# Lambda-layer residual block with group norm, convolutions and softmax keys

A Trainium2 kernel in raw Bass, and a series of changes to it. Each change is traced through the code, then its result is given.

The kernel walks over images in a loop that every engine runs on its own queue, and ordering between engines comes from counted semaphores. In `lam` the tensor engine builds position weights `w1` to `w5` in `ring[0]` and `ring[1]` and sums them against V in the banks of `ring[2]` and `ring[3]`, while the vector engine takes the statistics of the next image from X. In the `MIX` list the front of the next image, the output tiles of the current one and the `w0` weights for the next are interleaved over the four ring places; `take` waits until the prior holder of a place has been moved out. Output tiles go two ways: seven are finished by the vector engine, and nine pass from the vector engine through `relu_half` on the scalar engine to `add_x` on the GPSIMD engine. The sync queue loads X, Q and V, shuffles the sums through DRAM and stores the outputs.

## The inputs

The reference program's inputs, by name, type and shape:

~~~text
x: float32 [32, 512, 64, 64]
L0_conv_conv1_w: float32 [128, 512]
L0_conv_bn1_g: float32 [128]
L0_conv_bn1_b: float32 [128]
L0_conv_bn1_m: float32 [128]
L0_conv_bn1_v: float32 [128]
L0_conv_q_w: float32 [64, 128]
L0_conv_bnq_g: float32 [64]
L0_conv_bnq_b: float32 [64]
L0_conv_bnq_m: float32 [64]
L0_conv_bnq_v: float32 [64]
L0_conv_k_w: float32 [16, 128]
L0_conv_v_w: float32 [32, 128]
L0_conv_bnv_g: float32 [32]
L0_conv_bnv_b: float32 [32]
L0_conv_bnv_m: float32 [32]
L0_conv_bnv_v: float32 [32]
L0_conv_emb: float32 [16, 15, 15]
L0_conv_bn2_g: float32 [128]
L0_conv_bn2_b: float32 [128]
L0_conv_bn2_m: float32 [128]
L0_conv_bn2_v: float32 [128]
L0_conv_conv3_w: float32 [512, 128]
L0_conv_bn3_g: float32 [512]
L0_conv_bn3_b: float32 [512]
L0_conv_bn3_m: float32 [512]
L0_conv_bn3_v: float32 [512]
~~~

## The kernel

This version passes the check below. Parts that the changes do not touch are left out, as marked.

~~~python
from contextlib import ExitStack
import concourse.bass as bass
from concourse.bass import OrderedEngineSet
from concourse import mybir
F32 = mybir.dt.float32
BF16 = mybir.dt.bfloat16
ALU = mybir.AluOpType
ACT = mybir.ActivationFunctionType
AX_X = mybir.AxisListType.X
P = 128
EPS = 1e-5
GROUPS = 32
R = 15
PAD = (R - 1) // 2
CHUNK = 1024
HALF = 512
NPART = 3
SPLIT = [(0, 0), (0, 1), (0, 2), (1, 0), (1, 1), (2, 0)]
NG = len(SPLIT)
BLK = 8
WROWS = 21
WCOLS = 22
TROWS = 6 * WROWS
UNITS = 6
TILE_OF = [0, 1, 2, 1, 2, 3]
HALF_OF = [0, 0, 0, 1, 1, 1]
VSLOT = [0, 1, 2, 0]
NS = 8
GUARD = 8
BY_DVE = {0: (3, 5), 1: (1, 3, 5), 2: (1, 3), 3: (3,), 4: (3,), 5: (1, 3, 5, 7)}
ACT_SLOTS = [(u, s) for u in range(UNITS) for s in range(NS) if s not in BY_DVE[u]]
DVE_SLOTS = [(u, s) for u in range(UNITS) for s in range(NS) if s in BY_DVE[u]]
STATS_AT = {1: (0, 0, 0, 0, 2, 2, 2, 2), 2: (1, 1, 1, 2, 1, 1, 2, 1), 3: (2, 2, 2, 2, 2, 2, 2, 0)}
VEC_TILES = [0, 2, 3, 6, 9, 12, 15]
POOL_TILES = [n for n in range(16) if n not in VEC_TILES]
NVEC, NPOOL = len(VEC_TILES), len(POOL_TILES)
HEAD = 1
def front_only():
    return ["gm", "gv", "c0", "nb", "c1", "q0", "k0", "c2", "q1", "k1", "c3", "q2", "k2", "q3", "k3", "cl", "cp"]
def lead_names():
    return ["w0.0", "w0.1", "w0.2", "w0.3", "r0", "r1", "w0.4", "w0.5", "w0.6", "w0.7"]
def mix_names():
    order = ["c0", "nb", "c1", "q0", "k0", "o0.0", "o0.1", "c2", "q1", "k1", "o0.2", "o0.3", "c3", "q2", "k2", "q3", "k3",
             "o1.0", "o1.1", "o1.2", "o1.3", "cl", "o2.0", "cp", "o2.1", "o2.2", "w0.0", "o2.3", "w0.1"]
    lead = lead_names()[2:]
    for t in range(4):
        order += [f"o3.{t}", lead[2 * t], lead[2 * t + 1]]
    return order
def lam_names():
    return [f"w{u}.{s}" for u in range(1, UNITS) for s in range(NS)]
def placed(order, first=0):
    out, n = {}, first
    for name in order:
        if name[0] == "w":
            out[name] = int(name[3:]) % 2
        elif name[0] == "r":
            out[name] = int(name[1])
        elif name in ("gm", "gv"):
            out[name] = 1
        elif name.startswith("o3") or name in ("o2.2", "o2.3"):
            out[name] = 2 + int(name[3:]) % 2
        elif name == "cp":
            out[name] = out["cl"]
        else:
            out[name] = n % 4
            n += 1
    return out
def lambda_block(nc, x, w1, bn1, wq, bnq, wk, wv, bnv, emb, bn2, w3, bn3, out):
    B, C, H, W = x.shape
    N = H * W
    CT = C // P
    MID = w1.shape[0]
    QC = wq.shape[0]
    DK = wk.shape[0]
    DV = wv.shape[0]
    HEADS = QC // DK
    KV = DV + DK
    NCH = N // CHUNK
    NXB = W // BLK
    NYB = H // BLK
    XM = 10
    WPAD = W + 2 * PAD
    PT = N // P
    CPG = C // GROUPS
    KG = DK * NG
    ROW = NYB * DV
    PIX = BLK * BLK
    assert MID == P and HEADS * DV == P and DV == 32 and NCH == 4 and CT == 4 and HEADS == 4 and PIX == 64
    xv = x.rearrange("b (c p) h w -> b p c (h w)", p=P)
    ov = out.rearrange("b (c p) h w -> b p c (h w)", p=P)
    ctx = ExitStack()
    with ctx:
        def sb(name, shape, dt=F32):
            return ctx.enter_context(nc.sbuf_tensor(name, shape, dt))
        def sem(name):
            return ctx.enter_context(nc.semaphore(name))
        X = sb("X", [P, NCH, CT, CHUNK])
        region = sb("region", [P, 2 * 8192])
        Qt = sb("Qt", [P, HEADS * N], BF16)
        V = sb("V", [P, 3, NXB, ROW])
        S = sb("S", [P, HEADS, HALF])
# ... lines 102 to 134 left out
        qD = nc.dram_tensor("q_parts", (QC, NPART, N), BF16, kind="Internal").ap()
        vD = nc.dram_tensor("v_windows", (WPAD, WROWS, ROW), F32, kind="Internal").ap()
        hD = nc.dram_tensor("lambda_sums", (2, NCH, DV, HEADS, HALF), F32, kind="Internal").ap()
        vR = nc.dram_tensor("v_rest", (WPAD, ROW), F32, kind="Internal").ap()
        Q = Qt[0:KG, :].rearrange("p (hc n b) -> p hc n b", hc=HEADS * NCH, n=PIX)
# ... lines 140 to 149 left out
        T = [S[:, 0:2, :].rearrange("p h n -> p (h n)"), S[:, 2:4, :].rearrange("p h n -> p (h n)"), h1[:, 0, :], h1[:, 1, :]]
# ... lines 151 to 163 left out
        RR = R * R
# ... lines 165 to 168 left out
        ring = [ctx.enter_context(nc.psum_tensor(f"ring{i}", [P, CHUNK], F32)) for i in range(4)]
        def bank_of(k):
            return ring[2 + k // 2][:, (k % 2) * HALF:(k % 2 + 1) * HALF]
# ... lines 172 to 180 left out
        setup_zero = sem("setup_zero")
        w_full = sem("w_full")
        rem_full = sem("rem_full")
        gm_full = sem("gm_full")
# ... lines 185 to 212 left out
        soft_ready = sem("soft_ready")
        cl_ready = sem("cl_ready")
        clp_ready = sem("clp_ready")
        stats_ready = sem("stats_ready")
        gmean_ready = sem("gmean_ready")
        gve_ready = sem("gve_ready")
        gvar_ready = sem("gvar_ready")
        sqrt_done = sem("sqrt_done")
        w1e_ready = sem("w1e_ready")
        nb1_ready = sem("nb1_ready")
        whole_sum = sem("whole_sum")
        out_ready = sem("out_ready")
        half_sum = sem("half_sum")
        half_relu = sem("half_relu")
        pool_out = sem("pool_out")
        dve_link = sem("dve_link")
        x_in = [sem(f"x_in{j}") for j in range(NCH)]
        res_in = [sem(f"res_in{j}") for j in range(NCH)]
        out_done = [sem(f"out_done{j}") for j in range(NCH)]
        q_out = [sem(f"q_out{j}") for j in range(NCH)]
        q_in = [sem(f"q_in{j}") for j in range(NCH)]
        v_out = sem("v_out")
        v_in = [sem(f"v_in{t}") for t in range(4)]
        vrem_in = sem("vrem_in")
        h_out = [sem(f"h_out{i}") for i in range(2)]
        h_in = [sem(f"h_in{i}") for i in range(2)]
        PRO = front_only() + lead_names()
        LAM = lam_names()[:-4] + ["gm"] + lam_names()[-4:-2] + ["gv"] + lam_names()[-2:]
        LAM_END = lam_names()
        MIX = mix_names()
        END = [f"o{n // 4}.{n % 4}" for n in range(16)]
        AT_PRO = placed(PRO)
        AT_MIX = placed(MIX)
        AT_LAM = placed(LAM)
        AT_LAM_END = placed(LAM_END)
        AT_END = {name: n % 4 for n, name in enumerate(END)}
        def moved(name, im):
            if name[0] == "w":
                at = (int(name[1]), int(name[3:]))
                if at in ACT_SLOTS:
                    return [(w_by_act, im * len(ACT_SLOTS) + ACT_SLOTS.index(at) + 1)]
                return [(w_by_dve, im * len(DVE_SLOTS) + DVE_SLOTS.index(at) + 1)]
            if name == "acc2":
                return [(sum_by_act, im * 4 + 3), (sum_by_dve, im * 4 + 3)]
            if name == "acc3":
                return [(sum_by_act, im * 4 + 4), (sum_by_dve, im * 4 + 4)]
            if name[0] == "o":
                n = int(name[1]) * CT + int(name[3:])
                if n in POOL_TILES:
                    return [(half_sum, im * NPOOL + HEAD + POOL_TILES.index(n) + 1)]
                return [(out_ready, im * NVEC + HEAD + VEC_TILES.index(n) + 1)]
            if name in ("gm", "gv", "nb", "r0", "r1", "cl", "cp"):
                s = {"gm": gmean_ready, "gv": gvar_ready, "nb": nb1_ready, "r0": rem_by_act, "r1": rem_by_dve,
                     "cl": cl_ready, "cp": clp_ready}[name]
                return [(s, im + 1)]
            return [({"c": h1_ready, "q": r1_ready, "k": vs_ready}[name[0]], im * NCH + int(name[1]) + 1)]
        def prior(order, at, before):
            holds, out = dict(before), {}
            for name in order:
                out[name] = holds.get(at[name])
                holds[at[name]] = name
            return out
        LAST_LEAD = {0: "w0.6", 1: "w0.7"}
        BEFORE_PRO = prior(PRO, AT_PRO, {})
        BEFORE_LAM = prior(LAM, AT_LAM, LAST_LEAD)
        BEFORE_LAM_END = prior(LAM_END, AT_LAM_END, LAST_LEAD)
        BEFORE_MIX = prior(MIX, AT_MIX, {0: "w5.6", 1: "w5.7", 2: "acc2", 3: "acc3"})
        BEFORE_END = prior(END, AT_END, {0: "w5.6", 1: "w5.7", 2: "acc2", 3: "acc3"})
        def image_of(name, b):
            if name[0] in "oa" or (name[0] == "w" and name[1] != "0"):
                return b
            return b + 1
        def image_lam(name, b):
            return b + 1 if name in ("gm", "gv") else b
        block = ctx.enter_context(nc.Block())
        @block.sync
        def _(sp):
            def load_x(im, j):
                sp.dma_start(X[:, j, :, :], xv[im, :, :, j * CHUNK:(j + 1) * CHUNK]).then_inc(x_in[j], 16)
            def reload(b, j):
                sp.dma_start(X[:, j, :, :], xv[b, :, :, j * CHUNK:(j + 1) * CHUNK]).then_inc(res_in[j], 16)
            def store_q(im, j):
                sp.wait_ge(qparts_ready, im * NCH + j + 1)
                cols = slice(j * CHUNK, (j + 1) * CHUNK)
                sp.dma_start(qD[:, 0, cols], q0[:, cols]).then_inc(q_out[j], 16)
                sp.dma_start(qD[:, 1:NPART, cols], q12[:, :, cols]).then_inc(q_out[j], 16)
            def load_q(im, j):
                sp.wait_ge(q_out[j], im * 32 + 32)
                for g, (a, _e) in enumerate(SPLIT):
                    dst = bass.AP(Qt, g * (HEADS * N) + j * CHUNK, [[NG * HEADS * N, DK], [N, HEADS], [1, CHUNK]])
                    sp.dma_start(dst, qD[:, a, j * CHUNK:(j + 1) * CHUNK].rearrange("(h k) n -> k h n", k=DK))\
                        .then_inc(q_in[j], 16)
            def store_v(im):
                sp.wait_ge(vpad_ready, im * 3 + 3)
                sp.wait_ge(vx_ready, im * (3 * NCH) + 3 * NCH)
                for a, n in ((0, 8), (8, 8), (16, 5)):
                    sp.dma_start(vD[PAD:PAD + W, a:a + n, :],
                                 vX[:, 0:n, a // BLK:a // BLK + NYB, :].rearrange("x r m v -> x r (m v)"))\
                        .then_inc(v_out, 16)
                sp.dma_start(vR[PAD:PAD + W, :], vX[:, 5, 2:2 + NYB, :].rearrange("x m v -> x (m v)"))\
                    .then_inc(v_out, 16)
            def load_v(im):
                sp.wait_ge(v_out, im * 64 + 64)
                for t in range(3):
                    src = bass.AP(vD.tensor, t * TROWS * ROW, [[ROW, P], [BLK * WROWS * ROW, NXB], [1, ROW]])
                    sp.dma_start(V[:, t, :, :], src).then_inc(v_in[t], 16)
                sp.dma_start(Vrem, bass.AP(vR.tensor, 0, [[ROW, WCOLS], [BLK * ROW, NXB], [1, ROW]])).then_inc(vrem_in, 16)
            def load_v3(b):
                sp.wait_ge(first_done, b + 1)
                for p0, n, col in ((0, 84, 18), (84, 42, 4)):
                    src = bass.AP(vD.tensor, col * WROWS * ROW, [[ROW, n], [BLK * WROWS * ROW, NXB], [1, ROW]])
                    sp.dma_start(V[p0:p0 + n, 0, :, :], src).then_inc(v_in[3], 16)
            def shuffle(b, i):
                sp.wait_ge(sum_by_act, b * 4 + 2 * i + 2)
                sp.wait_ge(sum_by_dve, b * 4 + 2 * i + 2)
                sp.dma_start(hD[i].rearrange("c v h n -> (c v) (h n)"), S[:, :, :].rearrange("p h n -> p (h n)"))\
                    .then_inc(h_out[i], 16)
                sp.wait_ge(h_out[i], b * 16 + 16)
                for h in range(HEADS):
                    sp.dma_start(h2[h * DV:(h + 1) * DV, :, i, :], hD[i, :, :, h, :].rearrange("c v n -> v c n"))\
                        .then_inc(h_in[i], 16)
            def store_out(b, n):
                j, t = divmod(n, CT)
                if n in POOL_TILES:
                    sp.wait_ge(pool_out, b * NPOOL + HEAD + POOL_TILES.index(n) + 1)
                else:
                    sp.wait_ge(out_ready, b * NVEC + HEAD + VEC_TILES.index(n) + 1)
                sp.dma_start(ov[b, :, t, j * CHUNK:(j + 1) * CHUNK], X[:, j, t, :]).then_inc(out_done[j], 16)
            for j in range(NCH):
                sp.sem_inc(out_done[j], HEAD)
                load_x(0, j)
            sp.dma_start(w1r, w1).then_inc(setup_in, 16)
# ... lines 345 to 348 left out
            emb_at = o - 2 * 128 - 2 * RR
            for g in range(NG):
                dst = bass.AP(region, g * 16384 + emb_at, [[NG * 16384, DK], [1, RR]])
                sp.dma_start(dst, emb.rearrange("k a b -> k (a b)")).then_inc(setup_in, 16)
            sp.wait_ge(setup_pool, 1)
            for n, (bn, size) in enumerate([(bn1, MID), (bn2, P), (bnq, QC), (bnv, DV)]):
                for a in range(4):
                    sp.dma_start(par[0:size, a, n:n + 1],
# ... lines 357 to 364 left out
            sp.wait_ge(setup_zero, 1)
            for x0 in (0, PAD + W):
                for a in range(0, WROWS, BLK):
                    n = min(BLK, WROWS - a)
                    sp.dma_start(vD[x0:x0 + PAD, a:a + n, :],
                                 vX[0:PAD, 0:n, 0:NYB, :].rearrange("x r m v -> x r (m v)")).then_inc(setup_vd, 16)
                sp.dma_start(vR[x0:x0 + PAD, :], vX[0:PAD, 0, 0:NYB, :].rearrange("x m v -> x (m v)"))\
                    .then_inc(setup_vd, 16)
            sp.wait_ge(setup_vd, 8 * 16)
            for j in range(NCH):
                store_q(0, j)
                load_q(0, j)
            store_v(0)
            load_v(0)
            def lam(b, last):
                if not last:
                    for j in range(NCH):
                        sp.wait_ge(out_done[j], b * (16 * CT) + HEAD)
                        load_x(b + 1, j)
                load_v3(b)
                shuffle(b, 0)
                shuffle(b, 1)
            with nc.Fori(0, B - 1, engines=OrderedEngineSet([sp.engine]), hint_back_edge=True,
                         head_slot={sp.engine: 0}) as b:
                lam(b, False)
                store_q(b + 1, 0)
                load_q(b + 1, 0)
                store_out(b, 0)
                store_out(b, 1)
                store_q(b + 1, 1)
                load_q(b + 1, 1)
                store_out(b, 2)
                store_q(b + 1, 2)
                store_out(b, 3)
                store_q(b + 1, 3)
                load_q(b + 1, 2)
                store_v(b + 1)
                for n in range(4, 7):
                    store_out(b, n)
                load_v(b + 1)
                for n in range(7, 16):
                    store_out(b, n)
            e = B - 1
            for j in range(NCH):
                sp.wait_ge(out_done[j], e * (16 * CT) + HEAD)
                reload(e, j)
            lam(e, True)
            for n in range(16):
                store_out(e, n)
            for j in range(NCH):
                sp.wait_ge(out_done[j], B * 16 * CT + HEAD)
        N_SETUP_IN = 16 * (5 + NG + 16 + 4 * CT)
        @block.tensor
        def _(pe):
            def take(at, before, name, image, b):
                last = before[name]
                if last is not None:
                    for s, value in moved(last, image(last, b)):
                        pe.wait_ge(s, value)
                return ring[at[name]]
            def taps(u, xo, yo):
                v = int(yo == BLK - 1)
                if TILE_OF[u] == 3:
                    return E3[:, v, xo - 4, GUARD - yo:GUARD - yo + TROWS]
                e0 = GUARD + (6 * TILE_OF[u] - xo + 3) * WROWS - yo
                return Ep[:, v, e0:e0 + TROWS]
            def weights(dst, u, s):
                for i in range(4):
                    pix = 4 * s + i
                    xo, yo = 4 * HALF_OF[u] + pix // BLK, pix % BLK
                    last = nc.tensor.matmul(dst[0:TROWS, i * 256:(i + 1) * 256], taps(u, xo, yo),
                                            Q[:, :, xo * BLK + yo, :], start=(i % 2 == 0), stop=True,
                                            skip_group_check=True)
                last.then_inc(w_full, 1)
            def weights_rest(dst, half):
                for i in range(4):
# ... lines 441 to 445 left out
            def front(name, dst, im):
                kind, j = name[0], int(name[1])
                if kind == "c":
                    for hh in range(2):
                        for c in range(CT):
                            last = nc.tensor.matmul(dst[:, hh * HALF:(hh + 1) * HALF], w1e[:, c, :],
                                                    X[:, j, c, hh * HALF:(hh + 1) * HALF],
                                                    start=(c == 0), stop=(c == CT - 1))
                    last.then_inc(c_full, 1)
                elif kind == "q":
                    pe.wait_ge(h1_ready, im * NCH + j + 1)
                    for hh in range(2):
                        last = nc.tensor.matmul(dst[0:QC, hh * HALF:(hh + 1) * HALF], wqT[:, :],
                                                h1[:, j % 2, hh * HALF:(hh + 1) * HALF], start=True, stop=True)
                    last.then_inc(q_full, 1)
                else:
                    for i in range(CHUNK // P):
                        last = nc.tensor.matmul(dst[:, i * KV:(i + 1) * KV], h1[:, j % 2, i * P:(i + 1) * P],
                                                wkvT[:, :], start=True, stop=True)
                    last.then_inc(k_full, 1)
# ... lines 466 to 483 left out
            def wait_for(name, im):
# ... lines 485 to 496 left out
                elif name == "w0.0":
                    for j in range(NCH):
                        pe.wait_ge(q_in[j], im * (16 * NG) + 16 * NG)
            def conv3(name, dst):
                j, t = int(name[1]), int(name[3:])
# ... lines 502 to 536 left out
            def lam(b, with_next):
                before = BEFORE_LAM if with_next else BEFORE_LAM_END
                for u in range(UNITS):
                    t = TILE_OF[u]
                    for i in range(4):
                        if u < UNITS - 1:
                            for s in (2 * i, 2 * i + 1):
                                name = f"w{u + 1}.{s}"
                                weights(take(AT_LAM, before, name, image_lam, b), u + 1, s)
                        if i == 0:
                            if u == 0:
                                pe.wait_ge(half_sum, b * NPOOL + HEAD)
                                pe.wait_ge(out_ready, b * NVEC + HEAD)
                                pe.wait_ge(clp_ready, b + 1)
                            if u == 3:
                                pe.wait_ge(sum_by_act, b * 4 + 2)
                                pe.wait_ge(sum_by_dve, b * 4 + 2)
                            if u in (0, 3):
                                content(HALF_OF[u])
                            if u == 1:
                                pe.wait_ge(vrem_in, b * 16 + 16)
                                pe.wait_ge(rem_by_act, b + 1)
                                pe.wait_ge(rem_by_dve, b + 1)
                            if u < 3:
                                pe.wait_ge(v_in[t], b * 16 + 16)
                            elif t == 3:
                                pe.wait_ge(v_in[3], b * 32 + 32)
                            pe.wait_ge(w_by_act, b * len(ACT_SLOTS) + sum(a[0] <= u for a in ACT_SLOTS))
                            pe.wait_ge(w_by_dve, b * len(DVE_SLOTS) + sum(a[0] <= u for a in DVE_SLOTS))
                        for g in range(4 * i, 4 * i + 4):
                            for c in range(NCH):
                                yb, xb = 2 * c + g // 8, g % 8
                                last = nc.tensor.matmul(bank_of(i)[c * DV:(c + 1) * DV, (g % 4) * P:(g % 4 + 1) * P],
                                                        V[0:TROWS, VSLOT[t], xb, yb * DV:(yb + 1) * DV],
                                                        Wt[0:TROWS, u % 2, :, c * 16 + g, :],
                                                        start=False, stop=(u % 3 == 2), skip_group_check=True)
                        if u % 3 == 1:
                            rest(HALF_OF[u], i)
                        if u % 3 == 2:
                            last.then_inc(sum_full, 1)
                        elif u == 0 and i == 3:
                            last.then_inc(first_done, 1)
                        if with_next and (u, i) == (UNITS - 2, 1):
                            step(AT_LAM, before, "gm", image_lam, b)
                        if with_next and (u, i) == (UNITS - 2, 2):
                            step(AT_LAM, before, "gv", image_lam, b)
# ... lines 583 to 593 left out
            def at_image(name, b):
                return b
# ... lines 596 to 613 left out
        def move_rest(engine_copy, at, half):
            src = ring[at][96:96 + WCOLS, :].rearrange("p (n hb) -> p hb n", n=4)
            return engine_copy(Wrem[:, half, :, :, :].rearrange("p h b n -> p (h b) n"), src)
# ... lines 617 to 621 left out
        def _(act):
            def bn2_relu(b, j):
                if j == 0:
                    for i in range(2):
                        act.wait_ge(h_in[i], b * 64 + 64)
                part = h2[:, j, :, :].rearrange("p u n -> p (u n)")
                nc.scalar.activation(part, part, ACT.Relu, bias=pbi[:, 1:2], scale=psc[:, 1:2]).then_inc(h2_ready, 1)
            def softmax_exp(im, j):
                cols = slice(j * (CHUNK // P), (j + 1) * (CHUNK // P))
                act.wait_ge(kmax_done, im * NCH + j + 1)
                nc.scalar.activation(kS[:, cols, :], kS[:, cols, :], ACT.Exp).then_inc(kexp_done, 1)
            def spread_v(im, j):
                act.wait_ge(vs_ready, im * NCH + j + 1)
                a = 2 * j
                even = vS[0:W, :, :].rearrange("p (a i) v -> p i a v", i=4)
# ... lines 637 to 640 left out
            def relu_half(b, n):
                i = POOL_TILES.index(n)
                act.wait_ge(half_sum, b * NPOOL + HEAD + i + 1)
                nc.scalar.activation(T[i % 4], T[i % 4], ACT.Relu,
                                     bias=bcur[:, n % CT:n % CT + 1]).then_inc(half_relu, 1)
            def slot(at, im, u, s):
                act.wait_ge(w_full, im * (UNITS * NS) + u * NS + s + 1)
                move_weights(nc.scalar.copy, at, u, s).then_inc(w_by_act, 1)
            def sums(b, half, k):
                act.wait_ge(sum_full, b * 8 + half * 4 + k + 1)
                if k == 0:
                    if half == 0:
                        act.wait_ge(pool_out, b * NPOOL + HEAD)
                    else:
                        act.wait_ge(h_out[0], b * 16 + 16)
                move_sums(nc.scalar.copy, k).then_inc(sum_by_act, 1)
            def lam(b, with_next):
                act.wait_ge(v_out, b * 64 + 64)
                act.wait_ge(pool_out, b * NPOOL + HEAD)
                if with_next:
                    nc.scalar.activation(early[:, :], gvar[:, :], ACT.Sqrt)
                for u in range(UNITS):
                    if u < UNITS - 1:
                        for s in range(NS):
                            if (u + 1, s) in ACT_SLOTS:
                                slot(AT_LAM[f"w{u + 1}.{s}"], b, u + 1, s)
                            if u == 2 and s == 4:
                                sums(b, 0, 0)
                            if u == 2 and s == 7:
                                sums(b, 0, 2)
                            if with_next and (u, s) == (UNITS - 2, 6):
                                sqrt_of_var(b + 1)
                    else:
                        sums(b, 1, 0)
                        sums(b, 1, 2)
            def front(name, at, im, with_reload):
                kind, j = name[0], int(name[1])
                src = ring[at[name]]
                if kind == "c":
                    if j == 0:
                        act.wait_ge(nb1_ready, im + 1)
                    if j >= 2:
                        act.wait_ge(k_full, im * NCH + j - 1)
                    act.wait_ge(c_full, im * NCH + j + 1)
                    nc.scalar.activation(h1[:, j % 2, :], src[:, :], ACT.Relu, bias=nb1[:, 0:1]).then_inc(h1_ready, 1)
                    if with_reload:
                        act.dma_start(X[:, j, :, :], xv[im - 1, :, :, j * CHUNK:(j + 1) * CHUNK]).then_inc(res_in[j], 16)
                elif kind == "q":
                    act.wait_ge(q_full, im * NCH + j + 1)
                    for yb in range(2):
                        psum = src[0:QC, yb * HALF:(yb + 1) * HALF].rearrange("p (y b x) -> p x y b", y=BLK, x=BLK)
                        dst = q0[:, j * CHUNK:(j + 1) * CHUNK].rearrange("p (x y u b) -> p u x y b", x=BLK, y=BLK, u=2)
                        last = nc.scalar.activation(dst[:, yb, :, :, :], psum, ACT.Identity, bias=pbi[0:QC, 2:3])
                    last.then_inc(qh_ready, 1)
                else:
                    act.wait_ge(r1_ready, im * NCH + j + 1)
                    nc.scalar.copy(q12[:, 0, j * CHUNK:(j + 1) * CHUNK], r1[:, j % 2, :]).then_inc(qm_done, 1)
                    spread_v(im, j)
                    softmax_exp(im, j)
            def lead(name, at, im):
                if name[0] == "r":
                    if name == "r0":
                        act.wait_ge(rem_full, im * 2 + 1)
                        move_rest(nc.scalar.copy, at[name], 0).then_inc(rem_by_act, 1)
                elif (0, int(name[3:])) in ACT_SLOTS:
                    slot(at[name], im, 0, int(name[3:]))
            def load_q(im, j):
                act.wait_ge(q_out[j], im * 32 + 32)
                for g, (a, _e) in enumerate(SPLIT):
                    dst = bass.AP(Qt, g * (HEADS * N) + j * CHUNK, [[NG * HEADS * N, DK], [N, HEADS], [1, CHUNK]])
                    act.dma_start(dst, qD[:, a, j * CHUNK:(j + 1) * CHUNK].rearrange("(h k) n -> k h n", k=DK))\
                        .then_inc(q_in[j], 16)
            def keys_out(at, im):
                act.wait_ge(cl_full, im + 1)
                nc.scalar.copy(clS, ring[at["cl"]][96:96 + DK, 0:DV]).then_inc(cl_ready, 1)
            def sqrt_of_var(im):
                act.wait_ge(gvar_ready, im + 1)
                nc.scalar.activation(rstd[:, :], gvar[:, :], ACT.Sqrt).then_inc(sqrt_done, 1)
            act.wait_ge(setup_dve, 1)
            nc.scalar.activation(psc[:, :], par[:, 3, :], ACT.Sqrt).then_inc(setup_act, 1)
            sqrt_of_var(0)
            act.wait_ge(setup_vd, 8 * 16)
            for name in PRO:
                if name[0] in "wr":
                    lead(name, AT_PRO, 0)
                elif name == "cl":
                    keys_out(AT_PRO, 0)
                elif name[0] in "cqk" and name[1] in "0123":
                    front(name, AT_PRO, 0, False)
            with nc.Fori(0, B - 1, engines=OrderedEngineSet([act.engine]), hint_back_edge=True,
                         head_slot={act.engine: 0}) as b:
                lam(b, True)
                late = []
                for name in MIX:
                    if name[0] in "wr":
                        lead(name, AT_MIX, b + 1)
                    elif name == "cl":
                        keys_out(AT_MIX, b + 1)
                        load_q(b + 1, NCH - 1)
                    elif name[0] in "cqk" and name[1] in "0123":
                        front(name, AT_MIX, b + 1, True)
                    for n in late:
                        relu_half(b, n)
                    late = []
                    if name == "c0":
                        bn2_relu(b, 0)
                        bn2_relu(b, 1)
                    if name == "k0":
                        bn2_relu(b, 2)
                        bn2_relu(b, 3)
                    if name[0] == "o" and int(name[1]) * CT + int(name[3:]) in POOL_TILES:
                        late.append(int(name[1]) * CT + int(name[3:]))
                assert not late
            lam(B - 1, False)
            for j in range(NCH):
                bn2_relu(B - 1, j)
            for n in POOL_TILES:
                relu_half(B - 1, n)
        @block.vector
        def _(dve):
            class Chain:
                def __init__(self, base):
                    self.base, self.n = base, 0
# ... lines 764 to 773 left out
            def stats_part(im, n):
                j, hh, c = n // 8, n // 4 % 2, n % 4
                if n % 8 == 0:
                    dve.wait_ge(x_in[j], im * 16 + 16)
                return nc.vector.bn_stats(st[:, c, 2 * j + hh, :], X[:, j, c, hh * HALF:(hh + 1) * HALF])
            def gn_aggregate(chain, last, im):
                chain(last)
# ... lines 781 to 791 left out
            def gn_var(at, im):
                dve.wait_ge(gv_full, im + 1)
                nc.vector.tensor_scalar(gvar[:, :], ring[at["gv"]][:, 0:CT], EPS, None, ALU.add).then_inc(gvar_ready, 1)
# ... lines 795 to 803 left out
            def gn_bias(at, im):
                dve.wait_ge(nb_full, im + 1)
                nc.vector.tensor_tensor(nb1[:, :], pbi[:, 0:1], ring[at["nb"]][:, 0:1], ALU.subtract).then_inc(nb1_ready, 1)
            def keep_for_output(chain):
                chain(nc.vector.tensor_copy(rcur[:, :], rstd[:, :]))
                chain(nc.vector.tensor_scalar(r1cur[:, :], rstd[:, :], 1.0, None, ALU.add))
                chain(nc.vector.tensor_copy(bcur[:, :], bnew[:, :]))
            def slot(at, im, u, s):
                dve.wait_ge(w_full, im * (UNITS * NS) + u * NS + s + 1)
                move_weights(nc.vector.tensor_copy, at, u, s).then_inc(w_by_dve, 1)
            def sums(b, half, k):
                dve.wait_ge(sum_full, b * 8 + half * 4 + k + 1)
                if k == 1:
                    if half == 0:
                        dve.wait_ge(pool_out, b * NPOOL + HEAD)
                    else:
                        dve.wait_ge(h_out[0], b * 16 + 16)
                move_sums(nc.vector.tensor_copy, k).then_inc(sum_by_dve, 1)
            def lam(chain, b, with_next):
                n = 0
                dve.wait_ge(v_out, b * 64 + 64)
                dve.wait_ge(pool_out, b * NPOOL + HEAD)
                for u in range(UNITS):
                    if u < UNITS - 1:
                        for s in range(NS):
                            if (u + 1, s) in DVE_SLOTS:
                                slot(AT_LAM[f"w{u + 1}.{s}"], b, u + 1, s)
                            if with_next and (u, s) == (UNITS - 2, 3):
                                gn_mean(chain, AT_LAM, b + 1)
                            if with_next and (u, s) == (UNITS - 2, 5):
                                gn_var(AT_LAM, b + 1)
                            if u == 2 and s == 6:
                                sums(b, 0, 1)
                            if u == 3 and s == 0:
                                sums(b, 0, 3)
                            if with_next and u in STATS_AT:
                                for _ in range(STATS_AT[u][s]):
                                    last = stats_part(b + 1, n)
                                    n += 1
                                    if n == 8 * NCH:
                                        gn_aggregate(chain, last, b + 1)
                    else:
                        if with_next:
                            assert n == 8 * NCH
                            gn_rstd(chain, b + 1)
                        sums(b, 1, 1)
                        sums(b, 1, 3)
            def k_chunk(j):
                n = CHUNK // P
                k, m = kS[:, j * n:(j + 1) * n, :], kst[:, j * n:(j + 1) * n]
                return k, m, m.unsqueeze(2).to_broadcast([P, n, DK])
# ... lines 855 to 897 left out
            def output(chain, name, at, b):
# ... lines 899 to 904 left out
                if n in POOL_TILES:
                    i = POOL_TILES.index(n)
                    if i >= 4:
                        dve.wait_ge(pool_out, b * NPOOL + HEAD + i - 3)
                    elif i < 2:
                        dve.wait_ge(h_out[1], b * 16 + 16)
                    nc.vector.scalar_tensor_tensor(T[i % 4], X[:, j, t, :], rcur[:, t:t + 1],
                                                   src[:, :], ALU.mult, ALU.add).then_inc(half_sum, 1)
                else:
# ... lines 914 to 917 left out
                    nc.vector.scalar_tensor_tensor(X[:, j, t, :], src[:, :], bcur[:, t:t + 1], X[:, j, t, :],
                                                   ALU.add, ALU.max).then_inc(out_ready, 1)
            def lead(name, at, im):
                if name == "w0.0":
                    dve.wait_ge(vx_ready, im * (3 * NCH) + 3 * NCH)
                if name[0] == "r":
                    if name == "r1":
                        dve.wait_ge(rem_full, im * 2 + 2)
                        move_rest(nc.vector.tensor_copy, at[name], 1).then_inc(rem_by_dve, 1)
                elif (0, int(name[3:])) in DVE_SLOTS:
                    slot(at[name], im, 0, int(name[3:]))
            def mixed(chain, order, at, b, im):
                for name in order:
                    if name[0] in "wr":
                        lead(name, at, im)
                    elif name[0] == "o":
                        output(chain, name, at, b)
                    elif name == "nb":
                        gn_bias(at, im)
                    elif name == "cp":
                        content(chain, name, at, im)
                    elif name[0] in "qk":
                        front(chain, name, at, im)
                        if name == "k3":
                            softmax_sum(chain, im, NCH - 1)
# ... lines 943 to 987 left out
            nc.vector.tensor_copy(wqT[:, :], ring[1][:, 0:QC])
            nc.vector.tensor_copy(wkvT[:, :], ring[1][:, QC:QC + KV])
            chain(nc.vector.tensor_copy(vbias[:, :], ring[1][:, P:P + DV]))
            for n in range(8 * NCH):
                last = stats_part(0, n)
            gn_aggregate(chain, last, 0)
            gn_mean(chain, AT_PRO, 0)
            gn_var(AT_PRO, 0)
            gn_rstd(chain, 0)
            mixed(chain, PRO, AT_PRO, 0, 0)
            keep_for_output(chain)
            pre = chain.n
            LOOP_LINKS = 37
            with nc.Fori(0, B - 1, engines=OrderedEngineSet([dve.engine]), hint_back_edge=True,
                         head_slot={dve.engine: 0}) as b:
                chain = Chain(b * LOOP_LINKS + pre)
                lam(chain, b, True)
                mixed(chain, MIX, AT_MIX, b, b + 1)
                dve.wait_ge(half_relu, b * NPOOL + NPOOL)
                keep_for_output(chain)
                assert chain.n == LOOP_LINKS, chain.n
            chain = Chain((B - 1) * LOOP_LINKS + pre)
            lam(chain, B - 1, False)
            mixed(chain, END, AT_END, B - 1, B)
        @block.gpsimd
        def _(pool):
            nc.gpsimd.memset(par[:, :, :], 1.0).then_inc(setup_pool, 1)
            nc.gpsimd.memset(ident, 0.0).then_inc(setup_pool, 1)
            pool.wait_ge(setup_pool, 2)
            nc.gpsimd.affine_select(out=ident, in_=ident, compare_op=ALU.not_equal, fill=1.0, base=0,
                                    pattern=[[-1, P]], channel_multiplier=1).then_inc(setup_pool, 1)
            nc.gpsimd.memset(six, 0.0).then_inc(setup_gp, 1)
            n = 1
            for i in range(2):
                for gg in range(NG):
                    if SPLIT[gg][1] > i:
                        pool.wait_ge(setup_gp, n)
                        nc.gpsimd.memset(six[:, i, gg:gg + 1], -1.0).then_inc(setup_gp, 1)
# ... lines 1026 to 1029 left out
            nc.gpsimd.affine_select(out=rep0, in_=rep0, compare_op=ALU.not_equal, fill=1.0, base=0,
                                    pattern=[[-1, DK], [0, NG]], channel_multiplier=1).then_inc(setup_gp, 1)
            nc.gpsimd.memset(grp[:, :], 1.0 / CPG).then_inc(setup_gp, 1)
            n += 2
# ... lines 1034 to 1041 left out
            def pad_v(im, after, value):
                pool.wait_ge(after, value)
                pool.wait_ge(pool_out, im * NPOOL + HEAD)
                pool.sem_inc(vpad_turn, 1)
                nc.gpsimd.memset(vX[:, 0:7, 0, :], 0.0).then_inc(vpad_ready, 1)
                nc.gpsimd.memset(vX[:, 7, 8, :], 0.0).then_inc(vpad_ready, 1)
                nc.gpsimd.memset(vX[:, 0:6, 9, :], 0.0).then_inc(vpad_ready, 1)
            def split_q(im, j):
                cols = slice(j * CHUNK, (j + 1) * CHUNK)
                pool.wait_ge(qm_done, im * NCH + j + 1)
                nc.gpsimd.tensor_tensor(q12[:, 1, cols], r1[:, j % 2, :], q12[:, 0, cols], ALU.subtract)\
                    .then_inc(qparts_ready, 1)
            def add_x(b, n):
                j, t = divmod(n, CT)
                i = POOL_TILES.index(n)
                pool.wait_ge(half_relu, b * NPOOL + i + 1)
                nc.gpsimd.tensor_tensor(X[:, j, t, :], X[:, j, t, :], T[i % 4], ALU.add).then_inc(pool_out, 1)
            def mixed(b):
                last, outs = "v", 0
                for name in MIX:
                    if name[0] == "k":
                        if last == "v":
                            pool.wait_ge(vpad_ready, b * 3 + 6)
                        elif last == "o":
                            pool.wait_ge(pool_out, b * NPOOL + HEAD + outs)
                        split_q(b + 1, int(name[1]))
                        last = "k"
                    elif name[0] == "o" and int(name[1]) * CT + int(name[3:]) in POOL_TILES:
                        if last == "k":
                            pool.wait_ge(qparts_ready, (b + 1) * NCH + splits)
                        elif last == "v":
                            pool.wait_ge(vpad_ready, b * 3 + 6)
                        add_x(b, int(name[1]) * CT + int(name[3:]))
                        last, outs = "o", outs + 1
                    if name[0] == "k":
                        splits = int(name[1]) + 1
# ... lines 1078 to 1089 left out
_IN = ["x"] + ["L0_conv_" + n for n in (
    "conv1_w bn1_g bn1_b bn1_m bn1_v q_w bnq_g bnq_b bnq_m bnq_v k_w v_w bnv_g bnv_b bnv_m bnv_v emb "
    "bn2_g bn2_b bn2_m bn2_v conv3_w bn3_g bn3_b bn3_m bn3_v").split()]
def kernel(**inputs):
# ... lines 1094 to 1098 left out
    for name in _IN:
        a = np.ascontiguousarray(inputs[name])
        arrays[name + "_dram"] = a
        ap[name.replace("L0_conv_", "")] = nc.dram_tensor(name + "_dram", a.shape, mybir.dt.from_np(a.dtype),
                                                          kind="ExternalInput").ap()
    out = nc.dram_tensor("out_dram", inputs["x"].shape, F32, kind="ExternalOutput").ap()
# ... lines 1105 to 1110 left out
~~~

## The check

Each version is built for the chip and then run in the instruction-level simulator with its race detector on. The run must end, and the outputs must be finite and agree with the reference within bounds. A version can fail by a data race (a PSUM bank conflict among them), a semaphore race, a deadlock, NaN or inf, wrong values, a read of memory that it has not written, or a refusal by the build. The simulator fills memory that was never written with NaN and refuses most reads of bytes that still belong to an earlier tile.

## Change 1, to the kernel above

~~~diff
--- before.py
+++ after.py
@@ -27,7 +27,7 @@
 VSLOT = [0, 1, 2, 0]
 NS = 8
 GUARD = 8
-BY_DVE = {0: (3, 5), 1: (1, 3, 5), 2: (1, 3), 3: (3,), 4: (3,), 5: (1, 3, 5, 7)}
+BY_DVE = {0: (5, 7), 1: (1, 3, 5), 2: (1, 3), 3: (3,), 4: (3,), 5: (1, 3, 5, 7)}
 ACT_SLOTS = [(u, s) for u in range(UNITS) for s in range(NS) if s not in BY_DVE[u]]
 DVE_SLOTS = [(u, s) for u in range(UNITS) for s in range(NS) if s in BY_DVE[u]]
 STATS_AT = {1: (0, 0, 0, 0, 2, 2, 2, 2), 2: (1, 1, 1, 2, 1, 1, 2, 1), 3: (2, 2, 2, 2, 2, 2, 2, 0)}
@@ -38,14 +38,14 @@
 def front_only():
     return ["gm", "gv", "c0", "nb", "c1", "q0", "k0", "c2", "q1", "k1", "c3", "q2", "k2", "q3", "k3", "cl", "cp"]
 def lead_names():
-    return ["w0.0", "w0.1", "w0.2", "w0.3", "r0", "r1", "w0.4", "w0.5", "w0.6", "w0.7"]
+    return [f"w0.{s}" for s in range(NS)] + ["r0", "r1"]
 def mix_names():
     order = ["c0", "nb", "c1", "q0", "k0", "o0.0", "o0.1", "c2", "q1", "k1", "o0.2", "o0.3", "c3", "q2", "k2", "q3", "k3",
-             "o1.0", "o1.1", "o1.2", "o1.3", "cl", "o2.0", "cp", "o2.1", "o2.2", "w0.0", "o2.3", "w0.1"]
-    lead = lead_names()[2:]
+             "o1.0", "o1.1", "o1.2", "o1.3", "cl", "o2.0", "cp", "o2.1", "o2.2", "o2.3"]
+    lead = lead_names()
     for t in range(4):
-        order += [f"o3.{t}", lead[2 * t], lead[2 * t + 1]]
-    return order
+        order += [f"o3.{t}", lead[t]]
+    return order + lead[4:]
 def lam_names():
     return [f"w{u}.{s}" for u in range(1, UNITS) for s in range(NS)]
 def placed(order, first=0):
@@ -57,7 +57,7 @@
             out[name] = int(name[1])
         elif name in ("gm", "gv"):
             out[name] = 1
-        elif name.startswith("o3") or name in ("o2.2", "o2.3"):
+        elif name.startswith("o3"):
             out[name] = 2 + int(name[3:]) % 2
         elif name == "cp":
             out[name] = out["cl"]
@@ -272,7 +272,7 @@
                 out[name] = holds.get(at[name])
                 holds[at[name]] = name
             return out
-        LAST_LEAD = {0: "w0.6", 1: "w0.7"}
+        LAST_LEAD = {0: "r0", 1: "r1"}
         BEFORE_PRO = prior(PRO, AT_PRO, {})
         BEFORE_LAM = prior(LAM, AT_LAM, LAST_LEAD)
         BEFORE_LAM_END = prior(LAM_END, AT_LAM_END, LAST_LEAD)
@@ -398,11 +398,12 @@
                 store_out(b, 3)
                 store_q(b + 1, 3)
                 load_q(b + 1, 2)
+                load_q(b + 1, 3)
                 store_v(b + 1)
-                for n in range(4, 7):
+                for n in range(4, 8):
                     store_out(b, n)
                 load_v(b + 1)
-                for n in range(7, 16):
+                for n in range(8, 16):
                     store_out(b, n)
             e = B - 1
             for j in range(NCH):
@@ -704,12 +705,6 @@
                         move_rest(nc.scalar.copy, at[name], 0).then_inc(rem_by_act, 1)
                 elif (0, int(name[3:])) in ACT_SLOTS:
                     slot(at[name], im, 0, int(name[3:]))
-            def load_q(im, j):
-                act.wait_ge(q_out[j], im * 32 + 32)
-                for g, (a, _e) in enumerate(SPLIT):
-                    dst = bass.AP(Qt, g * (HEADS * N) + j * CHUNK, [[NG * HEADS * N, DK], [N, HEADS], [1, CHUNK]])
-                    act.dma_start(dst, qD[:, a, j * CHUNK:(j + 1) * CHUNK].rearrange("(h k) n -> k h n", k=DK))\
-                        .then_inc(q_in[j], 16)
             def keys_out(at, im):
                 act.wait_ge(cl_full, im + 1)
                 nc.scalar.copy(clS, ring[at["cl"]][96:96 + DK, 0:DV]).then_inc(cl_ready, 1)
@@ -736,7 +731,6 @@
                         lead(name, AT_MIX, b + 1)
                     elif name == "cl":
                         keys_out(AT_MIX, b + 1)
-                        load_q(b + 1, NCH - 1)
                     elif name[0] in "cqk" and name[1] in "0123":
                         front(name, AT_MIX, b + 1, True)
                     for n in late:
@@ -1003,7 +997,6 @@
                 chain = Chain(b * LOOP_LINKS + pre)
                 lam(chain, b, True)
                 mixed(chain, MIX, AT_MIX, b, b + 1)
-                dve.wait_ge(half_relu, b * NPOOL + NPOOL)
                 keep_for_output(chain)
                 assert chain.n == LOOP_LINKS, chain.n
             chain = Chain((B - 1) * LOOP_LINKS + pre)
~~~

The change reorders the `w0` and `r0`/`r1` leads, puts `o2.2` and `o2.3` in other ring places, moves two `w0` slots between engines, issues the last `load_q` from the sync queue, and drops the vector engine's `half_relu` wait. Two things are to be checked: whether each `relu_half` has read `bcur` before `keep_for_output` rewrites it, and whether `LAST_LEAD` names the last holders of `ring[0]` and `ring[1]`.

The last GPSIMD-finished tile is 14, `o3.2`, and the new `MIX` ends `o3.2`, `w0.2`, `o3.3`, `w0.3`, then `w0.4` to `w0.7`, `r0`, `r1`. `late` is served after the next name, so the scalar engine issues `relu_half(b, 14)` behind slot `w0.2` and ahead of slot `w0.3`. On `ring[1]` the holder before `w0.5` is `w0.3`, so `take` holds `w0.5` until `w_by_act` counts `w0.3`. With `BY_DVE[0]` at `(5, 7)` the vector engine awaits `w0.5` through `w_full` at `(b + 1) * 48 + 6`, and `keep_for_output` comes later on that queue. The scalar queue is strict FIFO (the Trainium skill, PSUM — Partial Sum Buffer), so a counted `w0.3` puts all nine reads of `bcur` before the rewrite.

`placed` sends even `w0` slots and `r0` to 0, odd slots and `r1` to 1. `PRO` and `MIX` both end with `r0`, `r1`, the names in `LAST_LEAD`. `w1.0` and `w1.1` therefore wait for `rem_by_act` and `rem_by_dve` at `b + 1`, and `lead` increments each once per image.

Verdict: it passes the check.

Result: the version passed the check.

## Change 2, to the kernel above

~~~diff
--- before.py
+++ after.py
@@ -31,6 +31,7 @@
 ACT_SLOTS = [(u, s) for u in range(UNITS) for s in range(NS) if s not in BY_DVE[u]]
 DVE_SLOTS = [(u, s) for u in range(UNITS) for s in range(NS) if s in BY_DVE[u]]
 STATS_AT = {1: (0, 0, 0, 0, 2, 2, 2, 2), 2: (1, 1, 1, 2, 1, 1, 2, 1), 3: (2, 2, 2, 2, 2, 2, 2, 0)}
+X_AFTER = [0, 8, 14, 20]
 VEC_TILES = [0, 2, 3, 6, 9, 12, 15]
 POOL_TILES = [n for n in range(16) if n not in VEC_TILES]
 NVEC, NPOOL = len(VEC_TILES), len(POOL_TILES)
@@ -228,6 +229,7 @@
         dve_link = sem("dve_link")
         x_in = [sem(f"x_in{j}") for j in range(NCH)]
         res_in = [sem(f"res_in{j}") for j in range(NCH)]
+        x_turn = sem("x_turn")
         out_done = [sem(f"out_done{j}") for j in range(NCH)]
         q_out = [sem(f"q_out{j}") for j in range(NCH)]
         q_in = [sem(f"q_in{j}") for j in range(NCH)]
@@ -380,8 +382,15 @@
                 if not last:
                     for j in range(NCH):
                         sp.wait_ge(out_done[j], b * (16 * CT) + HEAD)
+                        if j:
+                            sp.sem_inc(x_turn, 1)
+                            sp.wait_ge(w_full, b * (UNITS * NS) + NS + X_AFTER[j])
+                            sp.sem_inc(x_turn, 1)
                         load_x(b + 1, j)
-                load_v3(b)
+                        if j == 1:
+                            load_v3(b)
+                else:
+                    load_v3(b)
                 shuffle(b, 0)
                 shuffle(b, 1)
             with nc.Fori(0, B - 1, engines=OrderedEngineSet([sp.engine]), hint_back_edge=True,
@@ -1003,7 +1012,6 @@
                 chain = Chain(b * LOOP_LINKS + pre)
                 lam(chain, b, True)
                 mixed(chain, MIX, AT_MIX, b, b + 1)
-                dve.wait_ge(half_relu, b * NPOOL + NPOOL)
                 keep_for_output(chain)
                 assert chain.n == LOOP_LINKS, chain.n
             chain = Chain((B - 1) * LOOP_LINKS + pre)
~~~

The change spaces the sync queue's loads of the next image by `w_full` counts, issues `load_v3` after the second load, and removes the `half_relu` wait before `keep_for_output`. Two things are to be checked: whether every `w_full` count awaited in `lam` can be reached without a later sync-queue transfer, and whether every `relu_half` has read `bcur` before `keep_for_output` overwrites it.

The awaited counts are `b * 48` plus 16, 22 and 28, which are `w1.7`, `w2.5` and `w3.3`. The tensor engine issues them in steps `u` 0, 1 and 2, whose V waits are `v_in[0]` to `v_in[2]`, filled by the earlier `load_v`. `v_in[3]` is awaited only at `u` 5, and `sums` awaits `h_out[0]` in the second half. `stats_part` reaches `x_in[1]`, `x_in[2]` and `x_in[3]` after the vector slots that these counts need. The first place holds.

`relu_half` reads `bcur` on the scalar engine. In `MIX` the names `o3.1`, `r0` put `relu_half(b, 13)` directly behind the scalar copy for `r0`, and `relu_half(b, 14)` comes behind slot `w0.4`. The vector engine's later waits include `pool_out` at `b * 9 + 6`, covering five relus, and `w_full` for `w0.5`. Before that `w_full`, `take` passes `rem_by_act` for `w0.4` and `rem_by_dve` for `w0.5`; `o3.3` is released by `half_sum`, a vector count.

With the vector engine's `half_relu` wait gone, the copy of `bnew` into `bcur` is ordered after `r0` and no further. It races with tile 13's relu, the eighth of nine.

Verdict: it fails with a data race.

Result: the version failed with a data race.

~~~text
RaceCondition: Single-core race (core 0)
WRITE(bcur) without proper synchronization with prior op READ(bcur) which is Activation instruction #136, but this WRITE is only synchronized with Activation instructions through #135.
Prior Instruction I-3179 : ACT Activation wait:S[half_sum]>=R[Activation_tmp_3176] out=[dt.float32@region_set+9216:[[16384, 128], [1, 1024]]] in=[dt.float32@region_set+9216:[[16384, 128], [1, 1024]], dt.float32@bcur_set+1:[[4, 128], [1, 1]], 1, 0] func=ActivationFunctionType.Relu  update:S[half_relu]++1
Current Instruction I-4035 : DVE TensorCopy wait:S[dve_link]>=R[DVE_tmp_4032] out=[dt.float32@bcur_set:[[4, 128], [1, 4]]] in=[dt.float32@bnew_set:[[4, 128], [1, 4]]]  update:S[dve_link]++1
~~~

## Change 3, on top of change 1

~~~diff
--- before.py
+++ after.py
@@ -31,6 +31,7 @@
 ACT_SLOTS = [(u, s) for u in range(UNITS) for s in range(NS) if s not in BY_DVE[u]]
 DVE_SLOTS = [(u, s) for u in range(UNITS) for s in range(NS) if s in BY_DVE[u]]
 STATS_AT = {1: (0, 0, 0, 0, 2, 2, 2, 2), 2: (1, 1, 1, 2, 1, 1, 2, 1), 3: (2, 2, 2, 2, 2, 2, 2, 0)}
+X_AFTER = [0, 8, 14, 20]
 VEC_TILES = [0, 2, 3, 6, 9, 12, 15]
 POOL_TILES = [n for n in range(16) if n not in VEC_TILES]
 NVEC, NPOOL = len(VEC_TILES), len(POOL_TILES)
@@ -228,6 +229,7 @@
         dve_link = sem("dve_link")
         x_in = [sem(f"x_in{j}") for j in range(NCH)]
         res_in = [sem(f"res_in{j}") for j in range(NCH)]
+        x_turn = sem("x_turn")
         out_done = [sem(f"out_done{j}") for j in range(NCH)]
         q_out = [sem(f"q_out{j}") for j in range(NCH)]
         q_in = [sem(f"q_in{j}") for j in range(NCH)]
@@ -380,8 +382,15 @@
                 if not last:
                     for j in range(NCH):
                         sp.wait_ge(out_done[j], b * (16 * CT) + HEAD)
+                        if j:
+                            sp.sem_inc(x_turn, 1)
+                            sp.wait_ge(w_full, b * (UNITS * NS) + NS + X_AFTER[j])
+                            sp.sem_inc(x_turn, 1)
                         load_x(b + 1, j)
-                load_v3(b)
+                        if j == 1:
+                            load_v3(b)
+                else:
+                    load_v3(b)
                 shuffle(b, 0)
                 shuffle(b, 1)
             with nc.Fori(0, B - 1, engines=OrderedEngineSet([sp.engine]), hint_back_edge=True,
~~~

The change makes the sync queue's `load_x` for the second to fourth chunks of the next image wait for `w_full` counts from `X_AFTER`, and issues `load_v3` after the second chunk. Two things are to be checked: whether `w_full` can reach each awaited count while `stats_part` waits on `x_in`, and whether `load_v3` is issued without waiting on work that needs `v_in[3]`.

`X_AFTER` plus `NS` gives waits at `b * 48` plus 16, 22 and 28, the counts after `w1.7`, `w2.5` and `w3.3`. The vector engine first awaits `x_in[1]` at part 8, in step `u` 2 at slot 0, when all its `w1` and `w2` slots are moved. It awaits `x_in[2]` at part 16, `u` 2 slot 6, and `x_in[3]` at part 24, `u` 3 slot 3. `w2.5` needs `ring[1]` from `w2.3`, a vector slot of step 1; `w3.3` needs it from `w3.1`, a scalar slot. Each count is thus reached before the vector engine can stop on the load that the count releases.

`load_v3` now stands behind the wait for `w1.7` and its own `first_done` at `b + 1`. Both come from step 0: `w1.7` is issued at `i` 3, and `first_done` rises with the last matmul of the same `i`. Step 0 awaits `v_in[0]`. `v_in[3]` at `b * 32 + 32` is awaited only where `t == 3`, at `u` 5, and the two transfers of 16 supply it. `first_done` also ends step 0's reads of `V` slot 0, which `load_v3` overwrites.

Verdict: it passes the check.

Result: the version passed the check.

## Change 4, to the kernel above

~~~diff
--- before.py
+++ after.py
@@ -31,6 +31,7 @@
 ACT_SLOTS = [(u, s) for u in range(UNITS) for s in range(NS) if s not in BY_DVE[u]]
 DVE_SLOTS = [(u, s) for u in range(UNITS) for s in range(NS) if s in BY_DVE[u]]
 STATS_AT = {1: (0, 0, 0, 0, 2, 2, 2, 2), 2: (1, 1, 1, 2, 1, 1, 2, 1), 3: (2, 2, 2, 2, 2, 2, 2, 0)}
+X_AFTER = [0, 8, 14, 20]
 VEC_TILES = [0, 2, 3, 6, 9, 12, 15]
 POOL_TILES = [n for n in range(16) if n not in VEC_TILES]
 NVEC, NPOOL = len(VEC_TILES), len(POOL_TILES)
@@ -228,6 +229,7 @@
         dve_link = sem("dve_link")
         x_in = [sem(f"x_in{j}") for j in range(NCH)]
         res_in = [sem(f"res_in{j}") for j in range(NCH)]
+        x_turn = sem("x_turn")
         out_done = [sem(f"out_done{j}") for j in range(NCH)]
         q_out = [sem(f"q_out{j}") for j in range(NCH)]
         q_in = [sem(f"q_in{j}") for j in range(NCH)]
@@ -380,8 +382,15 @@
                 if not last:
                     for j in range(NCH):
                         sp.wait_ge(out_done[j], b * (16 * CT) + HEAD)
+                        if j:
+                            sp.sem_inc(x_turn, 1)
+                            sp.wait_ge(w_full, b * (UNITS * NS) + NS + X_AFTER[j])
+                            sp.sem_inc(x_turn, 1)
                         load_x(b + 1, j)
-                load_v3(b)
+                        if j == 1:
+                            load_v3(b)
+                else:
+                    load_v3(b)
                 shuffle(b, 0)
                 shuffle(b, 1)
             with nc.Fori(0, B - 1, engines=OrderedEngineSet([sp.engine]), hint_back_edge=True,
@@ -736,7 +745,6 @@
                         lead(name, AT_MIX, b + 1)
                     elif name == "cl":
                         keys_out(AT_MIX, b + 1)
-                        load_q(b + 1, NCH - 1)
                     elif name[0] in "cqk" and name[1] in "0123":
                         front(name, AT_MIX, b + 1, True)
                     for n in late:
@@ -1003,7 +1011,6 @@
                 chain = Chain(b * LOOP_LINKS + pre)
                 lam(chain, b, True)
                 mixed(chain, MIX, AT_MIX, b, b + 1)
-                dve.wait_ge(half_relu, b * NPOOL + NPOOL)
                 keep_for_output(chain)
                 assert chain.n == LOOP_LINKS, chain.n
             chain = Chain((B - 1) * LOOP_LINKS + pre)
~~~

The change spaces the next image's `load_x` calls by `w_full` counts, moves `load_v3` between them, removes the scalar engine's in-loop `load_q` call, and removes the `half_relu` wait before `keep_for_output`. Two things are to be checked: whether every `relu_half` has read `bcur` before `keep_for_output` rewrites it, and whether `q_in[3]` reaches the count awaited at `w0.0` for every image.

In `MIX`, `relu_half(b, 13)` follows the scalar copy for `r0`, and the vector engine's later waits reach the scalar engine no further than that copy, through `rem_by_act`. The rewrite of `bcur` is therefore unordered with that read, a fault of its own. But `keep_for_output` stands behind the whole of `mixed`, so it matters only if `mixed` ends.

`q_in[3]` gets six transfers of 16 from the setup's `load_q(0, j)`, which makes 96. In the loop the sync queue calls `load_q(b + 1, j)` for 0, 1 and 2 only, and the scalar call for `NCH - 1` is gone. On the first trip the tensor engine reaches `w0.0` of image 1 and needs `1 * 96 + 96`, or 192, which nothing left can supply.

`w_full` stays at 48, and the scalar slot `w0.0` needs 49. `relu_half(0, 10)` is queued behind that slot, so `half_relu` stays at 5 and `add_x` for tile 10 needs 6. `pool_out` stays at 6 where `store_out(0, 10)` needs 7. `o2.3` follows `w0.0` in `MIX`, so the vector engine stops inside `mixed`, before the loop's first write of `bcur`.

Verdict: it deadlocks.

Result: the version deadlocked.

~~~text
DeadlockException: Deadlock detected!
simulate(): machine quiescent with 7 timeline(s) still parked — deadlock:
  The program has branches, so an instruction said to be still to come may never run.
  Core 0: PE is stuck at I-1847 (RegisterAlu, just before kernel.py:444): q_in3 (Sem177) is 96 and must be >= 192. Everything found on this core that adds to it has run; SP I-156 (DMACopy, kernel.py:305) is the last in program order.
  Core 0: ACT is stuck at I-3142 (TensorCopy, kernel.py:622): w_full (Sem110) is 48 and must be >= 49. PE I-741 (Matmult, kernel.py:444) adds 1 on each pass of its loop, and PE is stuck in that loop at I-1847; 87 more instructions would add to it.
[cut]
~~~
